# A change to a kernel

A Trainium2 kernel in raw Bass. Each change is traced through the code before it is run; then its result is given, and at the end why.

## The reference

~~~python
import numpy as np
import jax
import jax.numpy as jnp
def _softmax(x, axis=-1):
    return jax.nn.softmax(x, axis=axis)
def _gelu(x):
    return jax.nn.gelu(x, approximate=True)
def _silu(x):
    return jax.nn.silu(x)
def _sigmoid(x):
    return jax.nn.sigmoid(x)
def _layernorm(x, axis=-1, eps=1e-05):
    m = jnp.mean(x, axis=axis, keepdims=True)
    v = jnp.var(x, axis=axis, keepdims=True)
    return (x - m) / jnp.sqrt(v + eps)
def _scatter_add(tgt, idx, src, axis=0):
    return tgt.at[idx].add(src)
def _segment_sum(src, seg, n):
    return jax.ops.segment_sum(src, seg, n)
kernel_name = 'mk_rec_standalone_d1_rec_r8_cd14e1'
def setup_inputs(seed: int=0):
    np.random.seed(seed)
    _w = jnp.asarray
    def _rec_inputs():
        import jax
        import jax.numpy as jnp
        _rk = jax.random.key(seed)
        r_F = -7.10856e-05 + 0.999911 * jax.random.normal(jax.random.fold_in(_rk, 1), (2048, 64, 128), jnp.float32)
        return r_F
    r_F = _rec_inputs()
    def _L0_rec_setup():
        import jax, jax.numpy as jnp
        import numpy as np
        B, NF, D = (1024, 64, 128)
        key = jax.random.key(seed)
        k1, k2, k3, k4 = jax.random.split(key, 4)
        F = jax.random.normal(k1, (B, NF, D), dtype=jnp.float32)
        W = jax.random.normal(k2, (NF, NF, D), dtype=jnp.float32) * 0.05
        K_w = jax.random.normal(k3, (D, D), dtype=jnp.float32) * (1.0 / np.sqrt(D))
        Q_w = jax.random.normal(k4, (D, D), dtype=jnp.float32) * (1.0 / np.sqrt(D))
        return {'F': F, 'W': W, 'K_w': K_w, 'Q_w': Q_w}
    _L0_rec_all = _L0_rec_setup()
    _L0_rec_in = {k: v for k, v in _L0_rec_all.items() if k in ('W', 'K_w', 'Q_w')}
    del _L0_rec_all
    return {'r_F': r_F, 'L0_rec_W': _L0_rec_in['W'], 'L0_rec_K_w': _L0_rec_in['K_w'], 'L0_rec_Q_w': _L0_rec_in['Q_w']}
def reference(r_F, L0_rec_W, L0_rec_K_w, L0_rec_Q_w):
    import jax
    import jax.numpy as jnp
    def _L0_rec_ref(F, W, K_w, Q_w):
        import jax, jax.numpy as jnp
        import numpy as np
        B, NF, D = (1024, 64, 128)
        Kf = jnp.einsum('bjd,ed->bje', F, K_w)
        S = jnp.einsum('bid,bjd->bij', F, Kf)
        out = jnp.einsum('bij,ijd->bid', S, W)
        out = out + jnp.einsum('bid,ed->bie', F, Q_w)
        return out
    y = _L0_rec_ref(r_F, L0_rec_W, L0_rec_K_w, L0_rec_Q_w)
    return y
_drawn_inputs = setup_inputs
def setup_inputs(seed=0):
    import zlib
    import numpy as np
    out = dict(_drawn_inputs(seed))
    spreads = {}
    factors = {}
    for name, (base, spread) in spreads.items():
        noise = np.random.default_rng([zlib.crc32(name.encode()), seed]).standard_normal(out[name].shape)
        drawn = base * np.exp(spread * noise) if base else spread * noise
        out[name] = jnp.asarray(drawn.astype(out[name].dtype))
    for name, factor in factors.items():
        out[name] = (out[name] * factor).astype(out[name].dtype)
    return out
~~~

## The kernel

This version passes the check below.

~~~python
from contextlib import ExitStack
import concourse.bass as bass
from concourse import mybir
F32 = mybir.dt.float32
F32R = mybir.dt.float32r
ALU = mybir.AluOpType
COPY = mybir.ActivationFunctionType.Copy
P = 128
D = 128
N = 64
B = 2048
TILES = B // P
UNITS = 8
UB = P // UNITS
TOK = UB * N
KP = UB // 2
HALF = N // 2
IR = HALF // UNITS
BANK = 512
CK = BANK // (2 * N)
CHUNKS = UNITS * TOK // BANK
FIRST = 4
PIECES = FIRST * TOK // BANK
PAIRS = UNITS // 2
RING = 6
SPLIT = 3
OBUF = 5
WARM = 8
FILL = {2: 50}
FILL.update((t, 108) for t in range(3, TILES))
BOTH = [v for v in range(FIRST, TILES * UNITS) if v in (4, 5) or v >= UNITS and v % UNITS in (0, 4, 6)]
def build(nc, f_0, f_t, k_t, q_t, w, out):
    with ExitStack() as ctx:
        def sbuf(name, shape, dt=F32):
            return ctx.enter_context(nc.sbuf_tensor(name, shape, dt))
        def psum(name, shape):
            return ctx.enter_context(nc.psum_tensor(name, shape, F32))
        def sem(name):
            return ctx.enter_context(nc.semaphore(name))
        f_ring = sbuf("f_ring", [D, RING, 2, KP, 2, N])
        f_hi = sbuf("f_hi", [D, SPLIT, TOK], F32R)
        f_lo = sbuf("f_lo", [D, SPLIT, TOK], F32R)
        kf = sbuf("kf", [D, UNITS, KP, 2, N])
        s_t = sbuf("s_t", [P, HALF, P])
        w_sb = sbuf("w_sb", [P, HALF, D])
        q_out = sbuf("q_out", [D, 2, N, P])
        o_sb = sbuf("o_sb", [D, OBUF, 2, IR * P])
        k_raw, q_raw = s_t[:, 0, :], s_t[:, 1, :]
        k_hi = sbuf("k_hi", [D, D], F32R)
        k_lo = sbuf("k_lo", [D, D], F32R)
        q_hi = sbuf("q_hi", [D, D], F32R)
        q_lo = sbuf("q_lo", [D, D], F32R)
        zeros = f_hi[:, 2, 0:BANK]
        ps = psum("ps", [P, 8, BANK])
        f_half = [sem(f"f_half{n}") for n in range(4)]
        f_first = [sem(f"f_first{n}") for n in range(PIECES)]
        f_in = [sem(f"f_in{n}") for n in range(RING)]
        k_in, q_in, w_in = sem("k_in"), sem("q_in"), sem("w_in")
        o_stored = [sem(f"o_stored{n}") for n in range(OBUF)]
        zeros_done = sem("zeros_done")
        khi_done, klo_done = sem("khi_done"), sem("klo_done")
        qhi_done, qlo_done = sem("qhi_done"), sem("qlo_done")
        fhi_first, fhi_dve, flo_first = sem("fhi_first"), sem("fhi_dve"), sem("flo_first")
        fhi_done, flo_done = sem("fhi_done"), sem("flo_done")
        k_done, kf_copied = sem("k_done"), sem("kf_copied")
        q_done, q_copied = sem("q_done"), sem("q_copied")
        s_done, s_copied, s_copied_act = sem("s_done"), sem("s_copied"), sem("s_copied_act")
        o_done, out_done, out_half = sem("o_done"), sem("out_done"), sem("out_half")
        def wait(eng, semaphore, count):
            if count > 0:
                eng.wait_ge(semaphore, count)
        def f_cols(c):
            return f_ring[:, c // 4, c // 2 % 2, c % 2 * CK:(c % 2 + 1) * CK, :, :].rearrange("d k h i -> d (k h i)")
        def f_half_cols(h):
            return f_ring[:, 0, 0, h * (CK // 2):(h + 1) * (CK // 2), :, :].rearrange("d k h i -> d (k h i)")
        def half_cols(h):
            return slice(h * (BANK // 2), (h + 1) * (BANK // 2))
        def piece_cols(c):
            return slice(c % 2 * BANK, (c % 2 + 1) * BANK)
        def f_unit(v):
            return f_ring[:, v // 2 % RING, v % 2, :, :, :].rearrange("d k h i -> d (k h i)")
        def f_loads(v):
            return v // 2 // RING + (1 if v // 2 % RING >= 2 else 0)
        def scores_of(p):
            return ps[:, 2 * p:2 * p + 2, :].rearrange("p e (k s m) -> p s m (e k)", k=KP, s=2)
        def same_cols(p):
            return slice(2 * p * KP, 2 * (p + 1) * KP)
        def cross_cols(p):
            return slice(N + 2 * p * KP, N + 2 * (p + 1) * KP)
        def scores_of_unit(e):
            return ps[:, e, :].rearrange("p (k s m) -> p s m k", k=KP, s=2)
        def same_unit(e):
            return slice(e * KP, (e + 1) * KP)
        def cross_unit(e):
            return slice(N + e * KP, N + (e + 1) * KP)
        lower, upper = slice(0, N), slice(N, P)
        block = ctx.enter_context(nc.Block())
        @block.sync
        def _(sp):
            def load_half(h):
                sp.dma_start(f_half_cols(h), f_0[h // 2, :, half_cols(h % 2)]).then_inc(f_half[h], 16)
            def load_first(c):
                sp.dma_start(f_cols(c), f_0[c, :, :]).then_inc(f_first[c], 16)
            def load_f(p):
                sp.dma_start(f_ring[:, p % RING, :, :, :, :].rearrange("d u k h i -> d (u k h i)"),
                             f_t[p, :, :]).then_inc(f_in[p % RING], 16)
            def store(t, k):
                n = t * UNITS + k
                sp.wait_ge(out_done, n + 1)
                sp.dma_start(out[t, k, :, :],
                             o_sb[:, n % OBUF, :, :].rearrange("d s n -> d (s n)")).then_inc(o_stored[n % OBUF], 16)
            load_half(0)
            load_half(2)
            load_half(3)
            for c in range(2, PIECES):
                load_first(c)
            for p in range(2, RING):
                load_f(p)
            sp.dma_start(w_sb[:, :, :].rearrange("j m d -> j (m d)"), w).then_inc(w_in, 16)
            for t in range(TILES):
                if t >= 1:
                    for k in range(4, UNITS):
                        store(t - 1, k)
                if t < TILES - 1:
                    for k in range(4):
                        store(t, k)
            t = TILES - 1
            slot = t * UNITS % OBUF
            sp.wait_ge(out_half, 1)
            sp.dma_start(out[t, 0, :, 0:IR * P], o_sb[:, slot, 0, :]).then_inc(o_stored[slot], 16)
            sp.wait_ge(out_done, t * UNITS + 1)
            sp.dma_start(out[t, 0, :, IR * P:2 * IR * P], o_sb[:, slot, 1, :]).then_inc(o_stored[slot], 16)
            for k in range(1, UNITS):
                store(t, k)
            for n in range(OBUF):
                uses = len(range(n, TILES * UNITS, OBUF)) + (1 if n == slot else 0)
                sp.wait_ge(o_stored[n], 16 * uses)
        @block.scalar
        def _(act):
            def split_half(h):
                act.wait_ge(f_half[h], 16)
                nc.scalar.activation(f_hi[:, 0, half_cols(h)], f_half_cols(h), COPY).then_inc(fhi_first, 1)
            def split_first(c):
                act.wait_ge(f_first[c], 16)
                wait(act, q_done, 2 * (c // 2 - SPLIT) + 2)
                nc.scalar.activation(f_hi[:, c // 2 % SPLIT, piece_cols(c)], f_cols(c), COPY).then_inc(fhi_first, 1)
            def split_f(v):
                if v >= TILES * UNITS:
                    return
                act.wait_ge(f_in[v // 2 % RING], 16 * f_loads(v))
                act.wait_ge(q_done, 2 * (v - SPLIT) + 2)
                nc.scalar.activation(f_hi[:, v % SPLIT, :], f_unit(v), COPY).then_inc(fhi_done, 1)
            def copy_kf(t, c):
                act.wait_ge(k_done, t * CHUNKS + c + 1)
                nc.scalar.activation(kf[:, c // 2, c % 2 * CK:(c % 2 + 1) * CK, :, :].rearrange("d k h i -> d (k h i)"),
                                     ps[:, 2 * c % 8, :], COPY).then_inc(kf_copied, 1)
            def copy_q(t, c):
                act.wait_ge(q_done, t * CHUNKS + c + 1)
                if c == 0:
                    wait(act, out_done, (t - 1) * UNITS)
                at = c * CK
                nc.scalar.activation(
                    q_out[:, t % 2, :, :].rearrange("d i (h b) -> d i h b", h=2)[:, :, :, at:at + CK],
                    ps[:, (2 * c + 1) % 8, :].rearrange("d (k h i) -> d i h k", k=CK, h=2),
                    COPY).then_inc(q_copied, 1)
            def copy_s(t, p):
                act.wait_ge(s_done, t * UNITS + 2 * p + 2)
                src, same, cross = scores_of(p), same_cols(p), cross_cols(p)
                nc.scalar.activation(s_t[:, :, same], src[:, 0, :, :], COPY)
                nc.scalar.activation(s_t[upper, :, cross], src[lower, 1, :, :], COPY)
                nc.scalar.activation(s_t[lower, :, cross], src[upper, 1, :, :], COPY).then_inc(s_copied_act, 1)
            def load_next(t, j):
                p = t * PAIRS + j + RING
                if p < TILES * PAIRS:
                    act.wait_ge(s_done, t * UNITS + 2 * j + 2)
                    act.dma_start(f_ring[:, p % RING, :, :, :, :].rearrange("d u k h i -> d (u k h i)"),
                                  f_t[p, :, :]).then_inc(f_in[p % RING], 16)
            act.dma_start(k_raw, k_t).then_inc(k_in, 16)
            act.dma_start(f_half_cols(1), f_0[0, :, half_cols(1)]).then_inc(f_half[1], 16)
            act.dma_start(q_raw, q_t).then_inc(q_in, 16)
            act.wait_ge(k_in, 16)
            nc.scalar.activation(k_hi[:, :], k_raw, COPY).then_inc(khi_done, 1)
            split_half(0)
            split_half(1)
            act.wait_ge(q_in, 16)
            nc.scalar.activation(q_hi[:, :], q_raw, COPY).then_inc(qhi_done, 1)
            split_half(2)
            split_half(3)
            copy_kf(0, 0)
            copy_q(0, 0)
            split_first(3)
            copy_kf(0, 1)
            copy_q(0, 1)
            copy_kf(0, 2)
            split_first(5)
            copy_q(0, 2)
            copy_kf(0, 3)
            copy_q(0, 3)
            split_first(7)
            for c in range(4, CHUNKS):
                copy_kf(0, c)
                copy_q(0, c)
                if c == 7:
                    split_f(6)
                if c == 9:
                    split_f(7)
                if c == 13:
                    split_f(9)
            split_f(10)
            for t in range(1, TILES):
                copy_s(t - 1, 1)
                copy_s(t - 1, 3)
                load_next(t - 1, 0)
                for c in range(CHUNKS):
                    copy_kf(t, c)
                    copy_q(t, c)
                    if c in (3, 7, 11):
                        load_next(t - 1, c // 4 + 1)
                    if c % 4 == 1:
                        split_f(t * UNITS + 3 + c // 2)
                split_f((t + 1) * UNITS + 2)
            t, e = TILES - 1, UNITS - 1
            copy_s(t, 1)
            copy_s(t, 2)
            act.wait_ge(s_done, t * UNITS + e + 1)
            src, same, cross = scores_of_unit(e), same_unit(e), cross_unit(e)
            nc.scalar.activation(s_t[:, :, same], src[:, 0, :, :], COPY)
            nc.scalar.activation(s_t[upper, :, cross], src[lower, 1, :, :], COPY)
            nc.scalar.activation(s_t[lower, :, cross], src[upper, 1, :, :], COPY).then_inc(s_copied_act, 1)
        @block.vector
        def _(dve):
            def low_half(h):
                dve.wait_ge(fhi_first, h + 1)
                nc.vector.tensor_tensor(f_lo[:, 0, half_cols(h)], f_half_cols(h), f_hi[:, 0, half_cols(h)].bitcast(F32),
                                        ALU.subtract).then_inc(flo_first, 1)
            def low_piece(c):
                slot, cols = c // 2 % SPLIT, piece_cols(c)
                nc.vector.tensor_tensor(f_lo[:, slot, cols], f_cols(c), f_hi[:, slot, cols].bitcast(F32),
                                        ALU.subtract).then_inc(flo_first, 1)
            def low_first(c):
                dve.wait_ge(fhi_first, (c + 7) // 2)
                low_piece(c)
            def both_first(c):
                dve.wait_ge(f_first[c], 16)
                wait(dve, q_done, 2 * (c // 2 - SPLIT) + 2)
                if c == 4:
                    dve.wait_ge(k_done, 1)
                nc.vector.tensor_copy(f_hi[:, c // 2 % SPLIT, piece_cols(c)], f_cols(c)).then_inc(fhi_dve, 1)
                dve.wait_ge(fhi_dve, c // 2)
                low_piece(c)
            def low_unit(v):
                nc.vector.tensor_tensor(f_lo[:, v % SPLIT, :], f_unit(v), f_hi[:, v % SPLIT, :].bitcast(F32),
                                        ALU.subtract).then_inc(flo_done, 1)
            def low_f(v):
                if v >= TILES * UNITS:
                    return
                dve.wait_ge(fhi_done, sum(1 for x in range(FIRST, v + 1) if x not in BOTH))
                low_unit(v)
            def both_f(v):
                if v >= TILES * UNITS:
                    return
                dve.wait_ge(f_in[v // 2 % RING], 16 * f_loads(v))
                dve.wait_ge(q_done, 2 * (v - SPLIT) + 2)
                nc.vector.tensor_copy(f_hi[:, v % SPLIT, :], f_unit(v)).then_inc(fhi_dve, 1)
                dve.wait_ge(fhi_dve, 3 + sum(1 for x in BOTH if x <= v))
                low_unit(v)
            def copy_s(t, p):
                dve.wait_ge(s_done, t * UNITS + 2 * p + 2)
                src, same, cross = scores_of(p), same_cols(p), cross_cols(p)
                nc.vector.tensor_copy(s_t[:, :, same], src[:, 0, :, :])
                nc.vector.tensor_copy(s_t[upper, :, cross], src[lower, 1, :, :])
                nc.vector.tensor_copy(s_t[lower, :, cross], src[upper, 1, :, :]).then_inc(s_copied, 1)
            def sum_out(t, k):
                n = t * UNITS + k
                dve.wait_ge(o_done, n + 1)
                if k == 0:
                    dve.wait_ge(q_copied, (t + 1) * CHUNKS)
                again = 1 if n - OBUF == (TILES - 1) * UNITS else 0
                wait(dve, o_stored[n % OBUF], (n // OBUF + again) * 16)
                bank = 2 * k % 8
                nc.vector.tensor_tensor(
                    o_sb[:, n % OBUF, :, :], ps[:, bank:bank + 2, :],
                    q_out[:, t % 2, :, :].rearrange("d (s m) b -> d s (m b)", s=2)[:, :, k * IR * P:(k + 1) * IR * P],
                    ALU.add).then_inc(out_done, 1)
            def half_sum(k, half):
                t, bank = TILES - 1, 2 * k % 8
                n = t * UNITS + k
                return nc.vector.tensor_tensor(
                    o_sb[:, n % OBUF, half, :], ps[:, bank + half, :],
                    q_out[:, t % 2, half * HALF + k * IR:half * HALF + (k + 1) * IR, :].rearrange("d m b -> d (m b)"),
                    ALU.add)
            nc.vector.memset(zeros.bitcast(F32), 0.0).then_inc(zeros_done, 1)
            dve.wait_ge(khi_done, 1)
            nc.vector.tensor_tensor(k_lo[:, :], k_raw, k_hi[:, :].bitcast(F32),
                                    ALU.subtract).then_inc(klo_done, 1)
            low_half(0)
            low_half(1)
            dve.wait_ge(qhi_done, 1)
            nc.vector.tensor_tensor(q_lo[:, :], q_raw, q_hi[:, :].bitcast(F32),
                                    ALU.subtract).then_inc(qlo_done, 1)
            low_half(2)
            low_half(3)
            for c in range(2, PIECES, 2):
                both_first(c)
                low_first(c + 1)
            both_f(4)
            both_f(5)
            low_f(6)
            low_f(7)
            both_f(8)
            low_f(9)
            for t in range(TILES - 1):
                v = (t + 1) * UNITS
                copy_s(t, 0)
                low_f(v + 2)
                copy_s(t, 2)
                low_f(v + 3)
                both_f(v + 4)
                low_f(v + 5)
                both_f(v + 6)
                low_f(v + 7)
                both_f(v + 8)
                low_f(v + 9)
                for k in range(UNITS):
                    sum_out(t, k)
            t = TILES - 1
            copy_s(t, 0)
            e = UNITS - 2
            dve.wait_ge(s_done, t * UNITS + e + 1)
            src, same, cross = scores_of_unit(e), same_unit(e), cross_unit(e)
            nc.vector.tensor_copy(s_t[:, :, same], src[:, 0, :, :])
            nc.vector.tensor_copy(s_t[upper, :, cross], src[lower, 1, :, :])
            nc.vector.tensor_copy(s_t[lower, :, cross], src[upper, 1, :, :]).then_inc(s_copied, 1)
            n = t * UNITS
            dve.wait_ge(o_done, n + 1)
            dve.wait_ge(q_copied, TILES * CHUNKS)
            dve.wait_ge(o_stored[n % OBUF], n // OBUF * 16)
            half_sum(0, 0).then_inc(out_half, 1)
            half_sum(0, 1).then_inc(out_done, 1)
            for k in range(1, UNITS):
                sum_out(t, k)
        @block.tensor
        def _(pe):
            def three(dst, w_hi, w_lo, hi, lo):
                nc.tensor.matmul(dst, w_hi[:, :], hi, start=True, stop=False)
                nc.tensor.matmul(dst, w_hi[:, :], lo, start=False, stop=False)
                return nc.tensor.matmul(dst, w_lo[:, :], hi, start=False, stop=True)
            def k_product(c):
                three(ps[:, 2 * c % 8, :], k_hi, k_lo, f_hi[:, c // 2 % SPLIT, piece_cols(c)],
                      f_lo[:, c // 2 % SPLIT, piece_cols(c)]).then_inc(k_done, 1)
            def q_product(c):
                three(ps[:, (2 * c + 1) % 8, :], q_hi, q_lo, f_hi[:, c // 2 % SPLIT, piece_cols(c)],
                      f_lo[:, c // 2 % SPLIT, piece_cols(c)]).then_inc(q_done, 1)
            def k_halves(c):
                for h in range(2):
                    pe.wait_ge(flo_first, 2 * c + h + 1)
                    ins = three(ps[:, 2 * c, half_cols(h)], k_hi, k_lo, f_hi[:, 0, half_cols(2 * c + h)],
                                f_lo[:, 0, half_cols(2 * c + h)])
                ins.then_inc(k_done, 1)
            def project(t):
                for c in range(CHUNKS):
                    n = t * CHUNKS + c
                    if n < 2:
                        k_halves(n)
                        if n == 0:
                            pe.wait_ge(qlo_done, 1)
                        q_product(n)
                        continue
                    if n < PIECES:
                        pe.wait_ge(flo_first, n + 3)
                    elif n % 2 == 0:
                        pe.wait_ge(flo_done, n // 2 - FIRST + 1)
                    if c >= 4:
                        pe.wait_ge(kf_copied, n - 3)
                    elif t >= 1:
                        pe.wait_ge(s_copied_act if c % 2 else s_copied, (t - 1) * 2 + c // 2 + 1)
                    k_product(n)
                    if c >= 4:
                        pe.wait_ge(q_copied, n - 3)
                    q_product(n)
                    for x in range(FILL.get(t, 0) * c // CHUNKS, FILL.get(t, 0) * (c + 1) // CHUNKS):
                        pe.wait_ge(zeros_done, 1)
            def scores(t, e):
                v = t * UNITS + e
                for k in range(KP):
                    for h in range(2):
                        rows = f_ring[:, v // 2 % RING, v % 2, k, h, :].rearrange("d (s m) -> d s m", s=2)
                        if h:
                            rows = rows[:, ::-1, :]
                        ins = nc.tensor.matmul(ps[h * N:(h + 1) * N, e, k * N:(k + 1) * N],
                                               kf[:, e, k, h, :], rows, start=True, stop=True)
                ins.then_inc(s_done, 1)
            def scores_tile(t):
                for e in range(UNITS):
                    if t == 0:
                        pe.wait_ge(kf_copied, max(2 * e + 2, 13 + e // 2))
                        if e % 2:
                            pe.wait_ge(q_copied, 13 + e // 2)
                    elif e % 2 == 0:
                        pe.wait_ge(out_done, (t - 1) * UNITS + 5 + e // 2)
                    scores(t, e)
            def row_block(t, k):
                bank = 2 * k % 8
                for x in range(IR):
                    m = k * IR + x
                    for s in range(2):
                        half = slice(s * N, (s + 1) * N)
                        cols = s_t[half, m, :].rearrange("p (h b) -> p h b", h=2)
                        if s:
                            cols = cols[:, ::-1, :]
                        ins = nc.tensor.matmul(ps[:, bank + s, x * P:(x + 1) * P], w_sb[half, m, :], cols,
                                               start=True, stop=True)
                ins.then_inc(o_done, 1)
            def rows_tile(t):
                if t == 0:
                    pe.wait_ge(w_in, 16)
                if t == TILES - 1:
                    pe.wait_ge(s_copied, 2 * t + 2)
                    pe.wait_ge(s_copied_act, 2 * t + 3)
                for k in range(UNITS):
                    if k >= 4:
                        pe.wait_ge(out_done, t * UNITS + k - 3)
                    elif t < TILES - 1:
                        pe.wait_ge(kf_copied, (t + 1) * CHUNKS + 13 + k)
                        pe.wait_ge(q_copied, (t + 1) * CHUNKS + 13 + k)
                    row_block(t, k)
            pe.wait_ge(zeros_done, 1)
            for n in range(WARM):
                nc.tensor.matmul(ps[:, 0, :], zeros[:, 0:P], zeros, start=True, stop=True)
            pe.wait_ge(klo_done, 1)
            project(0)
            for t in range(TILES):
                scores_tile(t)
                if t < TILES - 1:
                    project(t + 1)
                rows_tile(t)
def kernel(r_F, L0_rec_W, L0_rec_K_w, L0_rec_Q_w):
    import numpy as np
    import concourse.bacc as bacc
    from concourse.bass_utils import run_bass_kernel_spmd
    f = np.asarray(r_F).reshape(B // (2 * UB), 2 * TOK, D)
    arrays = {
        "f_0": np.ascontiguousarray(f[:2].reshape(PIECES, BANK, D).transpose(0, 2, 1)),
        "f_t": np.ascontiguousarray(f.transpose(0, 2, 1)),
        "k_t": np.ascontiguousarray(np.asarray(L0_rec_K_w).T),
        "q_t": np.ascontiguousarray(np.asarray(L0_rec_Q_w).T),
        "w": np.ascontiguousarray(np.asarray(L0_rec_W).reshape(2, HALF, N, D).transpose(0, 2, 1, 3)).reshape(P, HALF * D),
    }
    nc = bacc.Bacc("TRN2", target_bir_lowering=False, num_devices=1, dynamic_dma_scratch_size=1024)
    args = [nc.dram_tensor(n, a.shape, F32, kind="ExternalInput").ap() for n, a in arrays.items()]
    out = nc.dram_tensor("out", (TILES, UNITS, D, 2 * IR * P), F32, kind="ExternalOutput").ap()
    build(nc, *args, out)
    r = run_bass_kernel_spmd(nc, [arrays], core_ids=[0])
    o = np.asarray(r.results[0]["out"]).reshape(TILES, UNITS, D, 2, IR, 2, N)
    return np.ascontiguousarray(o.transpose(0, 6, 5, 3, 1, 4, 2)).reshape(B, N, D)
~~~

## The check

Each version is built for the chip and then run in the instruction-level simulator with its race detector on. The run must end, and the outputs must be finite and agree with the reference within bounds. A version can fail by a data race, a semaphore race, a deadlock, NaN or inf, wrong values, a read of memory that it has not written, or a refusal by the build. The simulator fills memory that was never written with NaN and refuses most reads of bytes that still belong to an earlier tile.

## Change 1, to the kernel above

~~~diff
--- before.py
+++ after.py
@@ -25,9 +25,11 @@
 RING = 6
 SPLIT = 3
 OBUF = 5
-WARM = 8
-FILL = {2: 50}
-FILL.update((t, 108) for t in range(3, TILES))
+WARM = 7
+LATE = 2
+FILL = {2: 56}
+FILL.update((t, 108) for t in range(3, TILES - 1))
+FILL[TILES - 1] = 136
 BOTH = [v for v in range(FIRST, TILES * UNITS) if v in (4, 5) or v >= UNITS and v % UNITS in (0, 4, 6)]
 def build(nc, f_0, f_t, k_t, q_t, w, out):
     with ExitStack() as ctx:
@@ -50,7 +52,7 @@
         k_lo = sbuf("k_lo", [D, D], F32R)
         q_hi = sbuf("q_hi", [D, D], F32R)
         q_lo = sbuf("q_lo", [D, D], F32R)
-        zeros = f_hi[:, 2, 0:BANK]
+        zeros = f_hi[:, 2, 0:P]
         ps = psum("ps", [P, 8, BANK])
         f_half = [sem(f"f_half{n}") for n in range(4)]
         f_first = [sem(f"f_first{n}") for n in range(PIECES)]
@@ -66,6 +68,9 @@
         q_done, q_copied = sem("q_done"), sem("q_copied")
         s_done, s_copied, s_copied_act = sem("s_done"), sem("s_copied"), sem("s_copied_act")
         o_done, out_done, out_half = sem("o_done"), sem("out_done"), sem("out_half")
+        def q_bank(c):
+            late = c - (TILES * CHUNKS - LATE)
+            return ps[:, 4 + late if late >= 0 else (2 * c + 1) % 8, :]
         def wait(eng, semaphore, count):
             if count > 0:
                 eng.wait_ge(semaphore, count)
@@ -110,7 +115,7 @@
                 sp.dma_start(out[t, k, :, :],
                              o_sb[:, n % OBUF, :, :].rearrange("d s n -> d (s n)")).then_inc(o_stored[n % OBUF], 16)
             load_half(0)
-            load_half(2)
+            load_half(1)
             load_half(3)
             for c in range(2, PIECES):
                 load_first(c)
@@ -161,7 +166,7 @@
                 at = c * CK
                 nc.scalar.activation(
                     q_out[:, t % 2, :, :].rearrange("d i (h b) -> d i h b", h=2)[:, :, :, at:at + CK],
-                    ps[:, (2 * c + 1) % 8, :].rearrange("d (k h i) -> d i h k", k=CK, h=2),
+                    q_bank(t * CHUNKS + c).rearrange("d (k h i) -> d i h k", k=CK, h=2),
                     COPY).then_inc(q_copied, 1)
             def copy_s(t, p):
                 act.wait_ge(s_done, t * UNITS + 2 * p + 2)
@@ -176,8 +181,8 @@
                     act.dma_start(f_ring[:, p % RING, :, :, :, :].rearrange("d u k h i -> d (u k h i)"),
                                   f_t[p, :, :]).then_inc(f_in[p % RING], 16)
             act.dma_start(k_raw, k_t).then_inc(k_in, 16)
-            act.dma_start(f_half_cols(1), f_0[0, :, half_cols(1)]).then_inc(f_half[1], 16)
             act.dma_start(q_raw, q_t).then_inc(q_in, 16)
+            act.dma_start(f_half_cols(2), f_0[1, :, half_cols(0)]).then_inc(f_half[2], 16)
             act.wait_ge(k_in, 16)
             nc.scalar.activation(k_hi[:, :], k_raw, COPY).then_inc(khi_done, 1)
             split_half(0)
@@ -213,7 +218,8 @@
                 load_next(t - 1, 0)
                 for c in range(CHUNKS):
                     copy_kf(t, c)
-                    copy_q(t, c)
+                    if t < TILES - 1 or c < CHUNKS - LATE:
+                        copy_q(t, c)
                     if c in (3, 7, 11):
                         load_next(t - 1, c // 4 + 1)
                     if c % 4 == 1:
@@ -227,6 +233,8 @@
             nc.scalar.activation(s_t[:, :, same], src[:, 0, :, :], COPY)
             nc.scalar.activation(s_t[upper, :, cross], src[lower, 1, :, :], COPY)
             nc.scalar.activation(s_t[lower, :, cross], src[upper, 1, :, :], COPY).then_inc(s_copied_act, 1)
+            for c in range(CHUNKS - LATE, CHUNKS):
+                copy_q(t, c)
         @block.vector
         def _(dve):
             def low_half(h):
@@ -349,13 +357,17 @@
                 three(ps[:, 2 * c % 8, :], k_hi, k_lo, f_hi[:, c // 2 % SPLIT, piece_cols(c)],
                       f_lo[:, c // 2 % SPLIT, piece_cols(c)]).then_inc(k_done, 1)
             def q_product(c):
-                three(ps[:, (2 * c + 1) % 8, :], q_hi, q_lo, f_hi[:, c // 2 % SPLIT, piece_cols(c)],
+                three(q_bank(c), q_hi, q_lo, f_hi[:, c // 2 % SPLIT, piece_cols(c)],
                       f_lo[:, c // 2 % SPLIT, piece_cols(c)]).then_inc(q_done, 1)
             def k_halves(c):
-                for h in range(2):
-                    pe.wait_ge(flo_first, 2 * c + h + 1)
-                    ins = three(ps[:, 2 * c, half_cols(h)], k_hi, k_lo, f_hi[:, 0, half_cols(2 * c + h)],
-                                f_lo[:, 0, half_cols(2 * c + h)])
+                for h in range(2 * c, 2 * c + 2):
+                    dst, cols = ps[:, 2 * c, half_cols(h % 2)], half_cols(h)
+                    pe.wait_ge(fhi_first, h + 1)
+                    nc.tensor.matmul(dst, k_hi[:, :], f_hi[:, 0, cols], start=True, stop=False)
+                    pe.wait_ge(klo_done, 1)
+                    nc.tensor.matmul(dst, k_lo[:, :], f_hi[:, 0, cols], start=False, stop=False)
+                    pe.wait_ge(flo_first, h + 1)
+                    ins = nc.tensor.matmul(dst, k_hi[:, :], f_lo[:, 0, cols], start=False, stop=True)
                 ins.then_inc(k_done, 1)
             def project(t):
                 for c in range(CHUNKS):
@@ -377,7 +389,8 @@
                     k_product(n)
                     if c >= 4:
                         pe.wait_ge(q_copied, n - 3)
-                    q_product(n)
+                    if t < TILES - 1 or c < CHUNKS - LATE:
+                        q_product(n)
                     for x in range(FILL.get(t, 0) * c // CHUNKS, FILL.get(t, 0) * (c + 1) // CHUNKS):
                         pe.wait_ge(zeros_done, 1)
             def scores(t, e):
@@ -415,6 +428,9 @@
                 if t == 0:
                     pe.wait_ge(w_in, 16)
                 if t == TILES - 1:
+                    pe.wait_ge(s_copied_act, 2 * t + 2)
+                    for c in range(CHUNKS - LATE, CHUNKS):
+                        q_product(t * CHUNKS + c)
                     pe.wait_ge(s_copied, 2 * t + 2)
                     pe.wait_ge(s_copied_act, 2 * t + 3)
                 for k in range(UNITS):
@@ -422,12 +438,13 @@
                         pe.wait_ge(out_done, t * UNITS + k - 3)
                     elif t < TILES - 1:
                         pe.wait_ge(kf_copied, (t + 1) * CHUNKS + 13 + k)
-                        pe.wait_ge(q_copied, (t + 1) * CHUNKS + 13 + k)
+                        pe.wait_ge(q_copied, min((t + 1) * CHUNKS + 13 + k, TILES * CHUNKS - LATE))
+                    elif k == 2:
+                        pe.wait_ge(q_copied, TILES * CHUNKS)
                     row_block(t, k)
             pe.wait_ge(zeros_done, 1)
             for n in range(WARM):
-                nc.tensor.matmul(ps[:, 0, :], zeros[:, 0:P], zeros, start=True, stop=True)
-            pe.wait_ge(klo_done, 1)
+                nc.tensor.matmul(ps[:, 0, :], zeros, zeros.unsqueeze(1).broadcast_to([D, BANK // P, P]), start=True, stop=True)
             project(0)
             for t in range(TILES):
                 scores_tile(t)
~~~

### Trace

1. The diff, in order.
- Constants: `WARM` 8→7, `LATE = 2`, `FILL` 56 / 108 / 136 (only counts of `pe.wait_ge(zeros_done, 1)`).
- `zeros` shrinks to `f_hi[:, 2, 0:P]`, 128 columns.
- `q_bank(c)`: chunks 254 and 255 go to PSUM banks 4 and 5, the others stay at `(2c+1)%8`.
- Sync loads halves 0, 1, 3; Activation loads k, q, then half 2 (`f_half[2]`, `f_ring`).
- `copy_q` reads `q_bank`; for t=15, c=14,15 it moves after the last score copy.
- `q_product` writes `q_bank`; for 254 and 255 it moves to `rows_tile(15)`, after a wait on `s_copied_act`.
- `k_halves` has split waits and a new order of three matmuls; the `klo_done` wait before `project(0)` is gone.
- `rows_tile`: the `q_copied` wait is capped at 254, and k=2 of tile 15 waits for 256.
- The warm matmul has a broadcast moving operand.

2. Constants: TILES 16, CHUNKS 16, UNITS 8, CK 4, PIECES 8, SPLIT 3, so TILES*CHUNKS = 256. `FILL` waits need `zeros_done` ≥ 1, which the opening memset gives, so their number cannot block.

3. Does `zeros` still cover every byte that is read? The stationary operand is `zeros` [128,128]. The moving operand is [128,4,128] with a step of 0 in the middle and names the same 128 columns. Both lie in the memset range, and PE waits `zeros_done` first. The output `ps[:, 0, :]` has 512 columns, equal to 4·128, in one bank. A 3-D moving operand against a 2-D output also appears in `row_block` (`cols` is [64,2,64]). A repeated source element is only a read, and dim 0 still steps one partition. Legal by what is printed; whether `unsqueeze` and `broadcast_to` exist under those names is not printed here.

4. Who overwrites `zeros`, and who relied on columns 128..511 being cleared? Slot 2 is first filled by chunk 4: `both_first(4)` writes columns 0..511 after `dve.wait_ge(k_done, 1)`. `k_done` rises in `k_halves(0)`, behind all 7 warm matmuls, and matmuls complete in program order. Chunk 5 writes columns 512..1023 through `split_first(5)`. No reader sees the uncleared columns before chunk 4's copy. Closed by the `k_done` wait.

5. Input loads. Half 2 was `load_half(2)`: `f_half_cols(2)` from `f_0[1, :, half_cols(0)]`. The Activation line names the same destination, source and semaphore. Half 1 moves to sync with `f_0[0, :, half_cols(1)]`, as before. Each `f_half[n]` receives one DMA of 16, and `split_half(h)` waits for 16. `q_in` still has one DMA. The DMAs have disjoint destinations and separate semaphores, so their completion order is free.

6. `k_halves` without the early `klo_done`. For h=0: `pe.wait_ge(fhi_first, 1)`, then a read of `k_hi` and of `f_hi` half 0. Is `k_hi` written by then? Its increment is `khi_done`, which PE does not wait on directly. Activation issues the `k_hi` copy before `split_half(0)`, whose completion raises `fhi_first`. The Trainium skill (PSUM and TensorE pages) gives ScalarE a strict FIFO queue and says updates attached to an engine instruction fire on completion. `fhi_first` = 1 therefore comes after the `k_hi` write. The same inference carries `copy_s`, where only the third copy increments. Closed.

7. The other operands: `k_lo` is read after `klo_done` ≥ 1, and `f_lo` half h after `flo_first` ≥ h+1. c=0 takes h=0,1 and c=1 takes h=2,3, so `fhi_first` reaches 1..4 through `split_half` 0..3, in that order, before `split_first(3)`. Destinations are `ps[:, 0]` and `ps[:, 2]`, columns `h % 2`. Does the second half's `start=True` damage the first? It clears the bank's written bits, not its data, and half 0's three matmuls are already issued and complete in order; nothing more accumulates there. The three products are hi·hi, lo·hi, hi·lo, the same set as before. `q_product(0)` waits `qlo_done`, which follows `qhi_done` through Vector. Later k products stand behind the `klo_done` wait in PE order.

8. Could `s_t` (holding `k_raw`, `q_raw`) be overwritten before Vector reads it? Score copies wait `s_done`, raised after PE has passed `klo_done` and `qlo_done`. Closed.

9. `q_bank` for ordinary chunks: the index is now global, t·16+c. As 2·16 = 32 is divisible by 8, chunk 5 of tile 3 gives (2·53+1)%8 = 3, and the old reader form (2·5+1)%8 = 3. For c=254, late=0 gives bank 4; for 255, bank 5. Writer and reader use one function.

10. `project(15)`: n=254 waits `kf_copied` 251, writes k into bank 4, waits `q_copied` 251 and skips q. n=255 writes k into bank 6. Activation does `copy_kf(15,14)` and `copy_kf(15,15)` without q copies, so `q_copied` rests at 254. The remaining `split_f` calls in tile 15 have highest v=127, needing `q_done` ≥ 250, which chunk 249 supplies. v=129 and 130 return. No wait here needs 255.

11. `rows_tile(14)`: k=0..3 wait `kf_copied` 253, 254, 255, 256 and `q_copied` 253, 254, 254, 254. Banks are 0/1, 2/3, 4/5, 6/7. Bank 5 was last used by q chunk 250 (copied at 251), and bank 7 by q chunk 251 (copied at 252). Bank 4's k chunk 254 is covered by 255, bank 6's by 256. A cap of 254 is both reachable and enough.

12. `scores_tile(15)` waits `out_done` 117..120 before each pair of banks. Vector's tile 14 sums need `q_copied` ≥ 240 only. No cycle.

13. Late products. `s_copied_act` gets two increments per tile for tiles 0..14 = 30; `copy_s(15,1)` makes 31, `copy_s(15,2)` makes 32, unit 7 makes 33. PE waits 32: score banks 4 and 5 have then been read. The copies need `s_done` 124 and 126, given by scores already issued. Chunks 254/255 write banks 4 and 5 while Activation may read bank 7 and Vector banks 0, 1 or 6. No bank is shared.

14. Are their operands alive? Unit 127 sits in slot 127%3 = 1 of `f_hi` and `f_lo`. A next occupant would be unit 130, which never runs. PE already waited `flo_done` ≥ 124 at n=254. Both operands are intact.

15. Late copies. After unit 7's copy, Activation waits `q_done` 255, then 256. PE issues both q products before waiting `s_copied_act` 33, and unit 7's copy needs only `s_done` 128. So 33 and 256 are both reachable. The q copies write `q_out` slot 1; tile 13's sums were finished by the wait at c=0 for `out_done` 112. Activation may read bank 4 while PE writes bank 5, which are different banks.

16. `rows_tile(15)`: k=0 and k=1 use banks 0..3, freed by `s_copied` 32 and `s_copied_act` 33. k=2 uses 4/5 after `q_copied` 256. k=3 uses 6/7, whose scores were copied by Vector and Activation. k=4 onward waits `out_done` 121 and up. Is Vector stuck? It waits `o_done` 121 and `q_copied` 256, neither of which depends on its own sums. It then reads banks 0 and 1, and k=4 waits for the sum. Closed.

17. Semaphore ownership: `q_copied`, `fhi_first` and `s_copied_act` are raised by Activation alone, `q_done` and `k_done` by PE alone. Counts still rise in chunk order, so no wait can be met by a different increment.

18. Weighing. The riskiest new access is the late q write into banks 4 and 5; `pe.wait_ge(s_copied_act, 2 * t + 2)` closes its start and `pe.wait_ge(q_copied, TILES * CHUNKS)` at k=2 its end. Next is the `k_hi` read ordered only through `fhi_first`, closed by ScalarE's FIFO completion. A small residue remains in the broadcast operand's acceptance by the builder. No fault was found, so the version is expected to pass.

Verdict before the run: it passes the check (chance of passing: 91 in 100).

### Result

The version passed the check.

## Why change 1 passed

A near version failed with a data race:

~~~text
PsumBankConflict: PSUM bank conflict (core 0): PE WRITE(ps) and the earlier Activation READ(ps) both use PSUM bank 0, partitions 0-31, and nothing orders them: the earlier instruction is Activation instruction #757 and engine PE is only synchronized with Activation instructions through #756.
Prior Instruction I-1867 : ACT Activation wait:S[q_done]>=255 out=[dt.float32@q_out_set+8248:[[16384, 128], [64, 128], [1, 4]]] in=[dt.float32@ps_set:[[4096, 128], [1, 64], [64, 2], [128, 4]], 0, 1, 0] func=ActivationFunctionType.Copy  update:S[q_copied]++1
[cut]
~~~

From that version to this one:

~~~diff
--- before.py
+++ after.py
@@ -28,7 +28,7 @@
 WARM = 7
 LATE = 2
-FILL = {2: 50}
+FILL = {2: 56}
 FILL.update((t, 108) for t in range(3, TILES - 1))
-FILL[TILES - 1] = 108
+FILL[TILES - 1] = 136
 BOTH = [v for v in range(FIRST, TILES * UNITS) if v in (4, 5) or v >= UNITS and v % UNITS in (0, 4, 6)]
 def build(nc, f_0, f_t, k_t, q_t, w, out):
@@ -71,5 +71,5 @@
         def q_bank(c):
             late = c - (TILES * CHUNKS - LATE)
-            return ps[:, late if late >= 0 else (2 * c + 1) % 8, :]
+            return ps[:, 4 + late if late >= 0 else (2 * c + 1) % 8, :]
         def wait(eng, semaphore, count):
             if count > 0:
@@ -429,5 +429,5 @@
                     pe.wait_ge(w_in, 16)
                 if t == TILES - 1:
-                    pe.wait_ge(s_copied, 2 * t + 1)
+                    pe.wait_ge(s_copied_act, 2 * t + 2)
                     for c in range(CHUNKS - LATE, CHUNKS):
                         q_product(t * CHUNKS + c)
@@ -440,4 +440,6 @@
                         pe.wait_ge(kf_copied, (t + 1) * CHUNKS + 13 + k)
                         pe.wait_ge(q_copied, min((t + 1) * CHUNKS + 13 + k, TILES * CHUNKS - LATE))
+                    elif k == 2:
+                        pe.wait_ge(q_copied, TILES * CHUNKS)
                     row_block(t, k)
             pe.wait_ge(zeros_done, 1)
~~~

The change defers the last two q products (chunks 254 and 255) and their copies, so two PSUM banks carry one more write and read inside tile 15. That reuse needs an order at both ends.

The near version placed them in banks 0 and 1. Its message has Activation #757, waiting for `q_done` ≥ 255, read bank 0: this is `copy_q` of chunk 254. PE was synchronized only through #756, likely unit 7's last score copy, which raises `s_copied_act` to 33. The conflicting PE write is not identified by id. It is likely `row_block(15, 0)`, which waits for `s_copied` 32 and `s_copied_act` 33 but for no `q_copied`.

This version uses `4 + late`, banks 4 and 5. `pe.wait_ge(s_copied_act, 2 * t + 2)` is 32, reached when `copy_s(15, 2)` has read those score banks. The first rewrite is `row_block(15, 2)`, held by `pe.wait_ge(q_copied, TILES * CHUNKS)`, 256. Blocks 0 and 1 touch banks 0 to 3 only.

The rule is in the message and in the Trainium skill's PSUM page: two engines' accesses to one bank and quadrant must be ordered, and the chip raises a collision instead of stalling. Passing the simulator does not settle the chip.

The trace in hindsight. The forecast was right. Steps 13, 15 and 16 decided it: start of the reuse at `s_copied_act` 32, reachability of `q_copied` 256, and the k=2 wait before banks 4 and 5 are rewritten. Step 18 named this as the riskiest access, and the near version failed on exactly that kind of access. Step 3 left the builder's acceptance of `unsqueeze` and `broadcast_to` open, as those methods are not printed; the pass settles that for build and simulator. The pass agrees with step 6's ordering of `k_hi` through `fhi_first`, which rests on ScalarE's in-order queue in the Trainium skill; no chip run is shown.

To carry over. When a product and its evacuation are moved later into a reused PSUM bank, check both ends: a wait that the bank's previous reader has finished, and a wait on the new evacuation before the next write to that bank.
